# A change to a kernel

A Trainium2 kernel in Tile. Each change is traced through the code before it is run; then its result is given, and at the end why.

## The inputs

From the reference program:

~~~python
kernel_name = 'mk_seq_postln_d1_jaxref_r8_a663a2'
~~~

The reference program's inputs, by name, type and shape:

~~~text
L0_attn_x: float32 [1, 2048, 256]
L0_attn_Wq: float32 [256, 256]
L0_attn_Wkv_down: float32 [256, 64]
L0_attn_Wk_up: float32 [64, 256]
L0_attn_Wv_up: float32 [64, 256]
L0_ffn_gate_w: float32 [16, 256]
L0_ffn_w1: float32 [16, 176, 256]
L0_ffn_w2: float32 [16, 256, 176]
L0_ffn_w3: float32 [16, 176, 256]
L0_ffn_sw1: float32 [352, 256]
L0_ffn_sw2: float32 [256, 352]
L0_ffn_sw3: float32 [352, 256]
~~~

## The kernel

This version passes the check below.

~~~python
from contextlib import ExitStack
import numpy as np
import concourse.bass as bass
import concourse.tile as tile
from concourse import mybir
from concourse._compat import with_exitstack
from concourse.masks import make_identity
F32 = mybir.dt.float32
I32 = mybir.dt.int32
AF = mybir.ActivationFunctionType
ALU = mybir.AluOpType
AX = mybir.AxisListType
PSUM = bass.MemoryType.PSUM
P = 128
S, E = 2048, 256
H, HD, LAT = 16, 16, 64
NOPE, RD = 4, 12
G = 4
PAD = 32
LOW = HD + NOPE
ONE = HD
CH = 512
NCH = S // CH
NEXP, INTER, SHARED = 16, 176, 352
NF = NEXP * INTER
FTOT = NF + SHARED
H1, H2 = 112, INTER - 112
SCH = [(0, P), (P, P), (2 * P, SHARED - 2 * P)]
NSC = len(SCH)
TT = S // P
ROW = E + 2
NBLK = 28
WARM = 3
LAST = 2
OFTEN, SELDOM = 9, 12
DEPTH = 2
SCALE = 0.25
EPS = 1e-5
NEG = -1.0e30
@with_exitstack
def block_kernel(
    ctx: ExitStack,
    tc: tile.TileContext,
    x: bass.AP,
    wq: bass.AP,
    wkd: bass.AP,
    wk: bass.AP,
    wv: bass.AP,
    rope: bass.AP,
    gate: bass.AP,
    w1: bass.AP,
    w3: bass.AP,
    w2: bass.AP,
    out: bass.AP,
):
    nc = tc.nc
    const = ctx.enter_context(tc.tile_pool(name="const", bufs=1))
    ident = const.tile([P, P], F32, tag="ident", name="ident")
    make_identity(nc, ident)
    qmask = const.tile([P, CH], F32, tag="qmask", name="qmask")
    nc.gpsimd.memset(qmask, 0.0)
    nc.gpsimd.affine_select(
        out=qmask, in_=qmask, pattern=[[-1, CH]], base=CH - P, channel_multiplier=1,
        compare_op=ALU.is_ge, fill=NEG,
    )
    eps = const.tile([P, 1], F32, tag="eps", name="eps")
    nc.gpsimd.memset(eps, EPS)
    gw = const.tile([P, 2, NEXP], F32, tag="gw", name="gw")
    rank = const.tile([P, NEXP], F32, tag="rank", name="rank")
    nc.gpsimd.iota(
        rank, pattern=[[-1, NEXP]], base=NEXP, channel_multiplier=0,
        allow_small_or_imprecise_dtypes=True,
    )
    mv = const.tile([P, S // P, 2], F32, tag="mv", name="mv")
    xr = [const.tile([P, 4, ROW], F32, tag=f"xr{c}", name=f"xr{c}") for c in range(NCH)]
    w13 = const.tile([P, 2, NEXP, 2 * INTER], F32, tag="w13", name="w13")
    cs = [const.tile([P, 2, CH], F32, tag=f"cs{c}", name=f"cs{c}") for c in range(3)]
    sw1, sw3, sw2 = (
        cs[c].rearrange("p a n -> p (a n)")[:, : n * m].rearrange("p (n m) -> p n m", m=m)
        for c, n, m in ((0, 2, SHARED), (1, 2, SHARED), (2, NSC, E))
    )
    dram = ctx.enter_context(tc.tile_pool(name="dram", bufs=1, space=bass.MemoryType.DRAM))
    xg = dram.tile([NEXP * S + P, ROW], F32, tag="xg", name="xg")
    yg = dram.tile([2 * S, E], F32, tag="yg", name="yg")
    xT = [const.tile([P, 2, CH], F32, tag=f"xT{c}", name=f"xT{c}") for c in range(NCH)]
    before = const.tile([P, P], F32, tag="before", name="before")
    nc.gpsimd.memset(before, 1.0)
    nc.gpsimd.affine_select(
        out=before, in_=before, pattern=[[1, P]], base=0, channel_multiplier=-1,
        compare_op=ALU.is_gt, fill=0.0,
    )
    ones = const.tile([P, P], F32, tag="ones", name="ones")
    nc.gpsimd.memset(ones, 1.0)
    hot = const.tile([P, 2, TT, NEXP], F32, tag="hot", name="hot")
    gates = const.tile([P, 2, TT], F32, tag="gates", name="gates")
    slot = const.tile([P, 2, TT], I32, tag="slot", name="slot")
    room = const.tile([P, NEXP], F32, tag="room", name="room")
    nc.gpsimd.iota(
        room, pattern=[[S, NEXP]], base=0, channel_multiplier=0,
        allow_small_or_imprecise_dtypes=True,
    )
    fill = const.tile([P, NEXP], F32, tag="fill", name="fill")
    nc.gpsimd.tensor_copy(fill, room)
    rt = ctx.enter_context(tc.tile_pool(name="rt", bufs=2))
    number = const.tile([P, TT + 1], F32, tag="number", name="number")
    nc.gpsimd.iota(
        number, pattern=[[2 * P, TT + 1]], base=0, channel_multiplier=2,
        allow_small_or_imprecise_dtypes=True,
    )
    for c in range(NCH):
        nc.gpsimd.tensor_copy(
            xr[c][:, :, E : E + 1], number[:, 4 * c : 4 * c + 4].unsqueeze(2)
        )
    blank = hot.rearrange("p j t n -> p (j t n)")[:, :ROW]
    nc.gpsimd.memset(blank, 0.0)
    nc.gpsimd.tensor_copy(blank[:, E : E + 1], number[:, TT:])
    def pe(op, *args, **kw):
        tc.keep_in_program_order(op(*args, **kw))
    def matmul(*args, **kw):
        pe(nc.tensor.matmul, *args, **kw)
    def transpose(*args):
        pe(nc.tensor.transpose, *args)
    def inverse_root(var, n, name):
        def tile_(tag, dtype=F32):
            return rt.tile([P, n], dtype, tag=f"{tag}{n}", name=f"{tag}_{name}")
        v, guess, y = tile_("nv"), tile_("ng", I32), tile_("ny", I32)
        nc.vector.tensor_scalar(v, var, EPS, None, ALU.add)
        nc.vector.tensor_scalar(guess, v.bitcast(I32), 1, None, ALU.logical_shift_right)
        nc.vector.tensor_scalar(y, guess, -1.0, float(0x5F3759DF), ALU.mult, ALU.add)
        y = y.bitcast(F32)
        for i in range(3):
            a, b = tile_(f"na{i}"), tile_(f"nb{i}")
            nc.vector.scalar_tensor_tensor(a, y, -0.5, y, ALU.mult, ALU.mult)
            nc.vector.tensor_tensor(a, a, v, ALU.mult)
            nc.vector.scalar_tensor_tensor(b, a, 1.5, y, ALU.add, ALU.mult)
            y = b
        return y
    x1T = xT
    def normed(c):
        rstd = inverse_root(mv[:, 4 * c : 4 * c + 4, 1], 4, f"ln{c}")
        for t in range(4):
            nc.vector.tensor_scalar(
                xr[c][:, t, :E], xr[c][:, t, :E], mv[:, 4 * c + t, 0:1], rstd[:, t : t + 1],
                ALU.subtract, ALU.mult,
            )
    def turned(c, bank):
        for k in range(2):
            pt = bank(f"pt1_{c}_{k}")
            for t in range(4):
                transpose(pt[:, t * P : (t + 1) * P], xr[c][:, t, k * P : (k + 1) * P], ident)
            nc.vector.tensor_copy(x1T[c][:, k, :], pt)
    def choose(c, bank):
        lg = bank(f"lg{c}")[:, : 4 * NEXP].rearrange("p (t n) -> p t n", n=NEXP)
        for t in range(4):
            for k in range(2):
                matmul(
                    lg[:, t, :], lhsT=x1T[c][:, k, t * P : (t + 1) * P], rhs=gw[:, k, :],
                    start=(k == 0), stop=(k == 1),
                )
        def small(tag, last=NEXP):
            return rt.tile([P, 4, last], F32, tag=tag, name=f"{tag}_{c}")
        def wide(a):
            return a.to_broadcast([P, 4, NEXP])
        ranks = rank.unsqueeze(1).to_broadcast([P, 4, NEXP])
        top = small("top", 1)
        nc.vector.tensor_reduce(top[:, :, 0], lg, AX.X, ALU.max)
        pr = small("pr")
        nc.vector.tensor_tensor(pr, lg, wide(top), ALU.subtract)
        nc.scalar.activation(pr, pr, AF.Exp)
        tot = small("tot", 1)
        nc.vector.tensor_reduce(tot[:, :, 0], pr, AX.X, ALU.add)
        nc.vector.reciprocal(tot, tot)
        nc.vector.tensor_tensor(pr, pr, wide(tot), ALU.mult)
        tiles = slice(4 * c, 4 * c + 4)
        def first_of_largest(of, j):
            best = gates[:, j, tiles].unsqueeze(2)
            nc.vector.tensor_reduce(best[:, :, 0], of, AX.X, ALU.max)
            hit = small(f"hit{j}")
            nc.vector.tensor_tensor(hit, of, wide(best), ALU.is_equal)
            nc.vector.tensor_tensor(hit, hit, ranks, ALU.mult)
            at = small(f"at{j}", 1)
            nc.vector.tensor_reduce(at[:, :, 0], hit, AX.X, ALU.max)
            nc.vector.tensor_tensor(hot[:, j, tiles, :], ranks, wide(at), ALU.is_equal)
            return at
        at = first_of_largest(pr, 0)
        nc.gpsimd.tensor_copy(xr[c][:, :, E + 1 : ROW], at)
        rest = small("rest")
        nc.vector.scalar_tensor_tensor(rest, hot[:, 0, tiles, :], -2.0, pr, ALU.mult, ALU.add)
        first_of_largest(rest, 1)
        both = small("both")
        nc.vector.tensor_tensor(both, hot[:, 0, tiles, :], hot[:, 1, tiles, :], ALU.add)
        return both
    def settle(c, bank, both):
        tiles = slice(4 * c, 4 * c + 4)
        pc = bank(f"pc1_{c}")[:, : 8 * NEXP].rearrange("p (a t n) -> p a t n", t=4, n=NEXP)
        every = both.rearrange("p t n -> p (t n)")
        for a, w in enumerate((before, ones)):
            matmul(
                pc[:, a].rearrange("p t n -> p (t n)"), lhsT=w, rhs=every, start=True, stop=True
            )
        base = rt.tile([P, 4, NEXP], F32, tag="base", name=f"base{c}")
        nc.vector.tensor_copy(base[:, 0, :], fill)
        for t in range(3):
            nc.vector.tensor_tensor(base[:, t + 1, :], base[:, t, :], pc[:, 1, t, :], ALU.add)
        nc.vector.tensor_tensor(fill, base[:, 3, :], pc[:, 1, 3, :], ALU.add)
        nc.vector.tensor_tensor(base, base, pc[:, 0], ALU.add)
        of = rt.tile([P, 2, 4, NEXP], F32, tag="of", name=f"of{c}")
        nc.vector.tensor_tensor(
            of, hot[:, :, tiles, :], base.unsqueeze(1).to_broadcast([P, 2, 4, NEXP]), ALU.mult
        )
        place = rt.tile([P, 2, 4], F32, tag="place", name=f"place{c}")
        nc.vector.tensor_reduce(place, of, AX.X, ALU.add)
        nc.vector.tensor_copy(slot[:, :, tiles], place)
    scattered = []
    def disjoint(those, group, put):
        if those:
            tc.declare_no_dep(put, group=group, reason="no two go to the same rows")
        tc.add_to_no_dep_group(group, put)
        those.append(put)
    def wait_for(those, load):
        for put in those:
            tc.add_manual_dep(
                load.ins, put.name,
                mybir.DependencyInfo(mybir.DependencyClass.Sync, mybir.DependencyReason.DATA),
                reason="rows of any scatter",
            )
    def scatter(c, t):
        i = 4 * c + t
        for j in range(2):
            put = nc.gpsimd.indirect_dma_start(
                out=xg[:, :],
                out_offset=bass.IndirectOffsetOnAxis(ap=slot[:, j, i : i + 1], axis=0),
                in_=xr[c][:, t, :], in_offset=None,
            ).ins
            disjoint(scattered, "scatter", put)
    with ExitStack() as att:
        ap1 = att.enter_context(tc.tile_pool(name="ap1", bufs=1))
        kv = att.enter_context(tc.tile_pool(name="kv", bufs=8))
        wk1 = att.enter_context(tc.tile_pool(name="wk1", bufs=1))
        wk2 = att.enter_context(tc.tile_pool(name="wk2", bufs=2))
        wk3 = att.enter_context(tc.tile_pool(name="wk3", bufs=3))
        wkp = att.enter_context(tc.tile_pool(name="wkp", bufs=9))
        ps_sc = att.enter_context(tc.tile_pool(name="ps_sc", bufs=8, space=PSUM))
        wqs = [ap1.tile([P, 2, P], F32, tag=f"wqs{g}", name=f"wqs{g}") for g in range(G)]
        wkds = ap1.tile([P, 2, 2 * LAT], F32, tag="wkds", name="wkds")
        wks = [ap1.tile([P, P], F32, tag=f"wks{g}", name=f"wks{g}") for g in range(G)]
        wvs = ap1.tile([P, G * P], F32, tag="wvs", name="wvs")
        unit = ap1.tile([P, 1], F32, tag="unit", name="unit")
        nc.vector.tensor_reduce(
            unit, ident.rearrange("p (h d) -> p h d", d=PAD)[:, :, ONE], AX.X, ALU.add
        )
        cs.append(ap1.tile([P, 2, CH], F32, tag="cs3", name="cs3"))
        cq = [ap1.tile([P, CH], F32, tag=f"cq{c}", name=f"cq{c}") for c in range(NCH)]
        ckv = [ap1.tile([2 * LAT, CH], F32, tag=f"ckv{c}", name=f"ckv{c}") for c in range(NCH)]
        def load_x(c):
            nc.sync.dma_start(
                out=xr[c][:, :, :E], in_=x[c * CH : (c + 1) * CH, :].rearrange("(t p) e -> p t e", p=P)
            )
        def load_rope(c, queries, queue):
            of = rope[:, :, c * CH : (c + 1) * CH]
            for j in range(4):
                r = PAD * j
                if queries:
                    queue.dma_start(out=cq[c][r : r + LOW], in_=of[:LOW, 0, :])
                    queue.dma_start(out=cq[c][r + LOW : r + PAD], in_=of[NOPE:HD, 1, :])
                else:
                    queue.dma_start(out=cs[c][r : r + LOW], in_=of[:LOW])
                    queue.dma_start(out=cs[c][r + LOW : r + PAD], in_=of[NOPE:HD])
        sines = {}
        def load_weights(g, queue):
            of = slice(g * P, (g + 1) * P)
            for a in range(2):
                queue.dma_start(out=wks[g][a * LAT : (a + 1) * LAT], in_=wk[:LAT, a, of])
            sines[g] = wkp.tile([P, 2, P], F32, tag="pr", name=f"sines{g}")
            for a, to in enumerate((wqs[g], sines[g])):
                queue.dma_start(out=to, in_=wq[:, a, of].rearrange("(k p) m -> p k m", p=P))
        def double(g):
            w = wks[g].rearrange("p (h d) -> p h d", d=PAD)
            nc.gpsimd.tensor_copy(w[:, :, LOW:], w[:, :, NOPE:HD])
            for k in range(2):
                w, o = (
                    a[:, k].rearrange("p (h d) -> p h d", d=PAD) for a in (wqs[g], sines[g])
                )
                nc.gpsimd.tensor_copy(w[:, :, LOW:], o[:, :, NOPE:HD])
        load_x(0)
        for a in range(2):
            nc.scalar.dma_start(
                out=wkds[:, :, a * LAT : (a + 1) * LAT], in_=wkd.rearrange("(k p) l -> p k l", p=P)
            )
        load_weights(0, nc.scalar)
        load_rope(0, False, nc.sync)
        load_x(1)
        load_rope(0, True, nc.scalar)
        double(0)
        for a in range(2):
            nc.sync.dma_start(out=wvs[a * LAT : (a + 1) * LAT], in_=wv[:LAT])
        load_rope(1, False, nc.sync)
        load_rope(1, True, nc.sync)
        load_x(2)
        load_rope(2, False, nc.sync)
        load_rope(2, True, nc.sync)
        load_x(3)
        load_rope(3, False, nc.sync)
        load_rope(3, True, nc.sync)
        for g in range(1, G):
            load_weights(g, nc.sync)
        nc.sync.dma_start(out=gw, in_=gate.rearrange("(k p) n -> p k n", p=P))
        for k in range(2):
            for w, at, o, n in (
                (w1, 0, 0, H1), (w3, H1, H1, H2), (w1, INTER, H1, H2), (w3, INTER + H2, 0, H1),
            ):
                nc.sync.dma_start(
                    out=w13[:, k, :, at : at + n],
                    in_=w[k * P : (k + 1) * P, :NF].rearrange("p (n f) -> p n f", f=INTER)[
                        :, :, o : o + n
                    ],
                )
        def load_shared():
            for j, w in ((0, w1), (1, w3)):
                nc.sync.dma_start(
                    out=(sw1, sw3)[j], in_=w[:, NF:].rearrange("(k p) f -> p k f", p=P)
                )
            for i, (o, m) in enumerate(SCH):
                nc.sync.dma_start(out=sw2[:m, i, :], in_=w2[NF + o : NF + o + m, :])
        for e in range(NEXP):
            nc.sync.dma_start(
                out=xg[e * S : (e + 1) * S, :].rearrange("(r p) e -> p r e", p=P),
                in_=blank.unsqueeze(1).to_broadcast([P, TT, ROW]),
            )
        nc.sync.dma_start(
            out=xg[NEXP * S :, :], in_=blank
        )
        qs, ks, vs, qa, pm, avs = {}, {}, {}, {}, {}, {}
        def bank(name):
            return ps_sc.tile([P, CH], F32, tag="sc", name=name)
        def prologue(c):
            copy = nc.scalar.copy if c else nc.vector.tensor_copy
            for k in range(2):
                pt = bank(f"pt{c}_{k}")
                for t in range(4):
                    transpose(pt[:, t * P : (t + 1) * P], xr[c][:, t, k * P : (k + 1) * P], ident)
                copy(xT[c][:, k, :], pt)
            pc = bank(f"pc{c}")
            for k in range(2):
                matmul(
                    pc, lhsT=wkds[:, k, :], rhs=xT[c][:, k, :], start=(k == 0), stop=(k == 1)
                )
            copy(ckv[c], pc)
        def project_k(g, c):
            tmp = wk1.tile([P, 2, CH], F32, tag="rot", name=f"rot{g}_{c}")
            pk = [bank(f"pk{g}_{c}_{a}") for a in range(2)]
            for a in range(2):
                r = slice(a * LAT, (a + 1) * LAT)
                matmul(
                    pk[a], lhsT=wks[g][r], rhs=ckv[c][r], start=True, stop=True
                )
            nc.vector.scalar_tensor_tensor(
                tmp[:, 0, :], pk[0], unit, cs[c][:, 0, :], ALU.add, ALU.mult
            )
            if (g, c) == (0, 0):
                nc.vector.tensor_tensor(tmp[:, 1, :], pk[1], cs[c][:, 1, :], ALU.mult)
            else:
                nc.scalar.copy(tmp[:, 1, :], pk[1])
                nc.gpsimd.tensor_tensor(tmp[:, 1, :], tmp[:, 1, :], cs[c][:, 1, :], ALU.mult)
            ks[g, c] = kv.tile([P, CH], F32, tag="k", name=f"k{g}_{c}")
            nc.gpsimd.tensor_tensor(ks[g, c], tmp[:, 0, :], tmp[:, 1, :], ALU.add)
        def project_q(g, c):
            pq = bank(f"pq{g}_{c}")
            for k in range(2):
                matmul(
                    pq, lhsT=wqs[g][:, k], rhs=xT[c][:, k, :],
                    start=(k == 0), stop=(k == 1),
                )
            qs[g, c] = wk3.tile([P, CH], F32, tag="q", name=f"q{g}_{c}")
            if (g, c) == (0, 0):
                nc.vector.tensor_tensor(qs[g, c], pq, cq[c], ALU.mult)
            else:
                nc.scalar.copy(qs[g, c], pq)
                nc.gpsimd.tensor_tensor(qs[g, c], qs[g, c], cq[c], ALU.mult)
        def project_v(g, c):
            pv = [bank(f"pv{g}_{c}_{a}") for a in range(2)]
            for b in range(4):
                a = b % 2
                r = slice(a * LAT, (a + 1) * LAT)
                matmul(
                    pv[a][:, (b // 2) * P : (b // 2 + 1) * P],
                    lhsT=ckv[c][r, b * P : (b + 1) * P],
                    rhs=wvs[r, g * P : (g + 1) * P], start=True, stop=True,
                )
            v = kv.tile([P, CH], F32, tag="v", bufs=6, name=f"v{g}_{c}")
            for a in range(2):
                nc.scalar.copy(
                    v.rearrange("p (b a m) -> p b a m", a=2, m=P)[:, :, a, :],
                    pv[a][:, : 2 * P].rearrange("p (b m) -> p b m", m=P),
                )
            nc.gpsimd.memset(v.rearrange("p (h d) -> p h d", d=PAD)[:, :, ONE : ONE + 1], 1.0)
            vs[g, c] = v
        class Maxima:
            def __init__(self, g, c, t, kc):
                self.g, self.c, self.t, self.kc = g, c, t, kc
                self.n = CH if kc < c else (t + 1) * P
                if (g, c) not in pm:
                    pm[g, c] = wk3.tile([P, 4, 4, NCH], F32, tag="pm", name=f"pm{g}_{c}")
            def products(self, heads):
                g, c, t, kc, n = self.g, self.c, self.t, self.kc, self.n
                self.ps = {}
                for j in heads:
                    r = PAD * j
                    self.ps[j] = bank(f"m{g}_{c}_{t}_{kc}_{j}")
                    matmul(
                        self.ps[j][:, :n], lhsT=qs[g, c][r : r + PAD, t * P : (t + 1) * P],
                        rhs=ks[g, kc][r : r + PAD, :n], start=True, stop=True,
                    )
            def reductions(self):
                t, kc, n = self.t, self.kc, self.n
                for j, ps in self.ps.items():
                    to = pm[self.g, self.c][:, t, j, kc : kc + 1]
                    if kc == self.c:
                        nc.vector.tensor_tensor_reduce(
                            out=ps[:, :n], in0=ps[:, :n], in1=qmask[:, CH - n :], scale=1.0,
                            scalar=3.0 * NEG, op0=ALU.add, op1=ALU.max, accum_out=to,
                        )
                    else:
                        nc.vector.tensor_reduce(to, ps, AX.X, ALU.max)
        def negated(g, c):
            nm = wk1.tile([P, 4, 4, PAD], F32, tag="nm", name=f"nm{g}_{c}")
            nc.gpsimd.memset(nm, 0.0)
            nc.vector.tensor_reduce(
                nm[:, :, :, ONE], pm[g, c][:, :, :, : c + 1], AX.X, ALU.max, negate=True
            )
            return nm
        def shift(g, c, nm):
            pn = bank(f"pn{g}_{c}")
            for t in range(4):
                transpose(
                    pn[:, t * P : (t + 1) * P], nm[:, t].rearrange("p h d -> p (h d)"), ident
                )
            qa[g, c] = wk3.tile([P, CH], F32, tag="qa", name=f"qa{g}_{c}")
            nc.vector.tensor_tensor(qa[g, c], qs[g, c], pn, ALU.add)
        class Weighted:
            def __init__(self, g, c, kb, first, last):
                self.g, self.c, self.kb, self.first, self.last = g, c, kb, first, last
                self.n0 = max(0, kb - 4 * c) * P
                self.pr = {}
            def products(self, heads):
                g, c, kb, n0 = self.g, self.c, self.kb, self.n0
                self.ps = {}
                for j in heads:
                    r = PAD * j
                    self.ps[j] = bank(f"s{g}_{c}_{kb}_{j}")
                    matmul(
                        self.ps[j][:, n0:],
                        lhsT=ks[g, kb // 4][r : r + PAD, (kb % 4) * P : (kb % 4 + 1) * P],
                        rhs=qa[g, c][r : r + PAD, n0:], start=True, stop=True,
                    )
            def exponentials(self):
                g, c, kb, n0 = self.g, self.c, self.kb, self.n0
                for j, ps in self.ps.items():
                    pr = wkp.tile([P, CH], F32, tag="pr", name=f"p{g}_{c}_{kb}_{j}")
                    nc.scalar.activation(pr[:, n0:], ps[:, n0:], AF.Exp, scale=SCALE)
                    if kb >= 4 * c:
                        diag = pr[:, n0 : n0 + P]
                        nc.gpsimd.affine_select(
                            out=diag, in_=diag, pattern=[[1, P]], base=0, channel_multiplier=-1,
                            compare_op=ALU.is_ge, fill=0.0,
                        )
                    self.pr[j] = pr
            def values(self, alone):
                g, c, kb, n0 = self.g, self.c, self.kb, self.n0
                pv = bank(f"av{g}_{c}_{kb}")
                for j in range(4):
                    r = PAD * j
                    o = (kb % 4) * P + r
                    matmul(
                        pv[r : r + PAD, n0:], lhsT=vs[g, kb // 4][:, o : o + PAD],
                        rhs=self.pr[j][:, n0:], start=True, stop=True,
                    )
                if self.first:
                    avs[g, c] = wk2.tile([P, CH], F32, tag="avs", name=f"avs{g}_{c}")
                    nc.scalar.copy(avs[g, c], pv)
                    return
                to = avs[g, c][:, n0:]
                if alone:
                    nc.vector.tensor_tensor(to, to, pv[:, n0:], ALU.add)
                else:
                    more = wk2.tile([P, CH], F32, tag="more", name=f"more{g}_{c}_{kb}")
                    nc.scalar.copy(more[:, n0:], pv[:, n0:])
                    nc.gpsimd.tensor_tensor(to, to, more[:, n0:], ALU.add)
        def finish(g, c):
            po = ps_sc.tile([P, 4, 4, PAD], F32, tag="sc", name=f"po{g}_{c}")
            for t in range(4):
                transpose(
                    po[:, t].rearrange("p h d -> p (h d)"), avs[g, c][:, t * P : (t + 1) * P], ident
                )
            rs = wk2.tile([P, 4, 4, 1], F32, tag="rs", name=f"rs{g}_{c}")
            nc.vector.reciprocal(rs, po[:, :, :, ONE : ONE + 1])
            oh = wk2.tile([P, 4, 4, HD], F32, tag="oh", name=f"oh{g}_{c}")
            nc.vector.tensor_tensor(oh, po[:, :, :, :HD], rs.to_broadcast([P, 4, 4, HD]), ALU.mult)
            xg = xr[c][:, :, g * 4 * HD : (g + 1) * 4 * HD]
            adder = nc.vector if g == G - 1 else nc.gpsimd
            adder.tensor_tensor(xg, xg, oh.rearrange("p t h d -> p t (h d)"), ALU.add)
            if g == G - 1:
                for t in range(4):
                    st = wk2.tile([P, 6], F32, tag="st", name=f"st{c}_{t}")
                    nc.vector.bn_stats(st, xr[c][:, t, :E])
                    nc.vector.bn_aggr(mv[:, 4 * c + t, :], st)
        steps = []
        def diagonal_m(g, c):
            return [(g, c, t, c) for t in reversed(range(4))]
        def whole_m(g, c):
            return [(g, c, t, kc) for t in range(4) for kc in range(c)]
        def diagonal_s(g, c):
            return [(g, c, 4 * c + t) for t in range(4)]
        def whole_s(g, c, kcs):
            return [(g, c, 4 * kc + t) for kc in kcs for t in range(4)]
        def spread(whole, diagonal, n):
            out, whole = [], list(whole)
            for d in diagonal:
                out += whole[:n] + [d]
                whole = whole[n:]
            return out + whole
        def add(ms, ss, pattern=None):
            ms, ss = list(ms), list(ss)
            pattern = pattern or "1" * max(len(ms), len(ss))
            for p in pattern:
                steps.append((ms.pop(0) if ms else None, ss.pop(0) if p == "1" else None))
            assert not ms and not ss, (ms, ss)
        add(diagonal_m(0, 0), [], "0000")
        add(whole_m(0, 1), [], "0000")
        add(diagonal_m(0, 1), diagonal_s(0, 0))
        add(whole_m(0, 2), whole_s(0, 1, [0]), "00011011")
        add(diagonal_m(0, 2), diagonal_s(0, 1))
        add(whole_m(0, 3), whole_s(0, 2, [0, 1]), "000111101111")
        add(diagonal_m(0, 3), diagonal_s(0, 2))
        m = whole_m(1, 3)
        add(m[:4], [], "0000")
        add(
            spread(m[4:], diagonal_m(1, 3), 2) + diagonal_m(1, 2),
            spread(whole_s(0, 3, [0, 1, 2]), diagonal_s(0, 3), 2),
        )
        for g in range(1, G):
            add(
                spread(whole_m(g, 2), diagonal_m(g, 1), 2) + whole_m(g, 1),
                spread(whole_s(g, 3, [2, 1, 0]), diagonal_s(g, 3), 2),
            )
            if g + 1 == G:
                add(diagonal_m(g, 2), diagonal_s(g, 0))
                add([], diagonal_s(g, 1) + whole_s(g, 1, [0]))
                add([], whole_s(g, 2, [1, 0]) + diagonal_s(g, 2))
            else:
                m = whole_m(g + 1, 3)
                add(
                    spread(m[:8], diagonal_m(g, 0), 2),
                    spread(whole_s(g, 2, [1, 0]), diagonal_s(g, 2), 2),
                )
                add(
                    spread(m[8:], diagonal_m(g + 1, 3), 1),
                    spread(whole_s(g, 1, [0]), diagonal_s(g, 1), 1),
                )
                add(diagonal_m(g + 1, 0 if g + 2 == G else 2), diagonal_s(g, 0))
        m_first, m_last, s_first, s_last = {}, {}, {}, {}
        for i, (m, s) in enumerate(steps):
            if m:
                m_first.setdefault(m[:2], i)
                m_last[m[:2]] = i
            if s:
                s_first.setdefault(s[:2], i)
                s_last[s[:2]] = i
        at = {}
        chosen = {}
        def put(step, what, *args):
            at.setdefault(step, []).append(lambda: what(*args))
        for step, what, c in (
            (1, project_k, 1), (1, project_q, 1), (3, prologue, 2), (4, project_v, 0),
            (6, project_k, 2), (7, prologue, 3), (9, project_v, 1), (9, project_q, 2),
            (14, project_k, 3), (17, project_q, 3), (19, project_v, 2), (32, project_v, 3),
        ):
            if what is prologue:
                put(step, what, c)
            else:
                put(step, what, 0, c)
        for g in range(1, G):
            i = m_first[g, NCH - 1]
            put(5, double, g)
            for c in range(NCH):
                put(i + (-14, -11, -8, -6)[c], project_k, g, c)
                put(min(i + (32, 24, 13, -3)[c], m_first[g, c] - 3), project_q, g, c)
                put(i + (24, 22, 17, 13)[c], project_v, g, c)
        for (g, c), i in m_last.items():
            def late(i=i, g=g, c=c):
                nm = negated(g, c)
                put(i + 2, shift, g, c, nm)
            put(i, late)
            assert i + 3 <= s_first[g, c]
        for (g, c), i in s_last.items():
            put(i + (4 if g + 1 < G else 2), finish, g, c)
            if g == G - 1:
                put(i + 2, normed, c)
                if c != LAST:
                    put(i + 6, turned, c, bank)
                    put(i + 7, lambda c=c: chosen.update({c: choose(c, bank)}))
                    put(i + 11, lambda c=c: settle(c, bank, chosen[c]))
                    for t in range(4):
                        put(i + 12, scatter, c, t)
        put(s_first[G - 1, 3], load_shared)
        warm = bank("warm")
        for i in range(WARM):
            matmul(warm, lhsT=ones, rhs=qmask, start=True, stop=True)
        prologue(0)
        project_k(0, 0)
        project_q(0, 0)
        prologue(1)
        prior = None
        step = 0
        while step < len(steps) or prior or at:
            m, s = steps[step] if step < len(steps) else (None, None)
            m = m and Maxima(*m)
            s = s and Weighted(*s, step == s_first[s[:2]], step == s_last[s[:2]])
            if m and s:
                for some, others in (((0, 1), (2, 3)), ((2, 3), (0, 1))):
                    s.products(some)
                    m.products(others)
                    s.exponentials()
                    m.reductions()
            elif s:
                s.products(range(4))
                s.exponentials()
            elif m:
                m.products(range(4))
                m.reductions()
            if prior:
                prior.values(alone=not m)
            prior = s
            for what in at.pop(step, ()):
                what()
            step += 1
    fp1 = ctx.enter_context(tc.tile_pool(name="fp1", bufs=1))
    fp2 = ctx.enter_context(tc.tile_pool(name="fp2", bufs=2))
    fp3 = ctx.enter_context(tc.tile_pool(name="fp3", bufs=3))
    fp4 = ctx.enter_context(tc.tile_pool(name="fp4", bufs=4))
    ps_a = ctx.enter_context(tc.tile_pool(name="ps_a", bufs=2, space=PSUM))
    w2r = fp1.tile([P, 2, NEXP, E], F32, tag="w2r", name="w2r")
    parts = ((0, slice(0, H1)), (1, slice(H1, INTER)))
    for j, r, o in ((0, 0, slice(0, H1)), (1, 0, slice(H1, INTER)), (1, H2, slice(0, H1 - H2))):
        nc.sync.dma_start(
            out=w2r[r : r + o.stop - o.start, j],
            in_=w2[:NF, :].rearrange("(n q) e -> q n e", q=INTER)[o],
        )
    hidden_rows = [fp1.tile([P, 2, 2 * P], F32, tag=f"hT{i}", name=f"hT{i}") for i in range(3)]
    for a in hidden_rows:
        nc.gpsimd.memset(a[H2:H1, 1], 0.0)
    blocks = fp1.tile([P, 1], F32, tag="blocks", name="blocks")
    nc.gpsimd.iota(
        blocks, pattern=[[0, 1]], base=0, channel_multiplier=1,
        allow_small_or_imprecise_dtypes=True,
    )
    order = fp1.tile([P, NBLK], F32, tag="order", name="order")
    nc.gpsimd.iota(
        order, pattern=[[1, NBLK]], base=0, channel_multiplier=0,
        allow_small_or_imprecise_dtypes=True,
    )
    upto = fp1.tile([P, NEXP, NEXP], F32, tag="upto", name="upto")
    nc.gpsimd.memset(upto, 1.0)
    nc.gpsimd.affine_select(
        out=upto, in_=upto, pattern=[[1, NEXP], [-1, NEXP]], base=0, channel_multiplier=0,
        compare_op=ALU.is_ge, fill=0.0,
    )
    def spare(name):
        return ps_a.tile([P, CH], F32, tag="t", name=name)
    hs = {}
    def shared_hidden(c, i):
        o, m = SCH[i]
        pss = []
        for w in (sw1, sw3):
            ph = ps_a.tile([P, CH], F32, tag="h", name=f"h{c}_{i}")
            for k in range(2):
                matmul(
                    ph[:m, :], lhsT=w[:, k, o : o + m], rhs=x1T[c][:, k, :],
                    start=(k == 0), stop=(k == 1),
                )
            pss.append(ph)
        u = fp2.tile([P, CH], F32, tag="u", name=f"u{c}_{i}")
        nc.scalar.activation(u[:m, :], pss[0][:m, :], AF.Silu)
        hs[c, i] = fp4.tile([P, CH], F32, tag="h", name=f"sh{c}_{i}")
        nc.vector.tensor_tensor(hs[c, i][:m, :], u[:m, :], pss[1][:m, :], ALU.mult)
    def shared_out(c):
        for half in range(2):
            pz = ps_a.tile([P, 2, E], F32, tag="y", name=f"pz{c}_{half}")
            for t in range(2):
                o = (2 * half + t) * P
                for i, (_, m) in enumerate(SCH):
                    matmul(
                        pz[:, t, :], lhsT=hs[c, i][:m, o : o + P], rhs=sw2[:m, i, :],
                        start=(i == 0), stop=(i == NSC - 1),
                    )
            r = xr[c][:, 2 * half : 2 * half + 2, :E]
            nc.vector.tensor_tensor(r, r, pz, ALU.add)
    def shared(c):
        for i in range(NSC):
            shared_hidden(c, i)
        shared_out(c)
    def table():
        count = fp1.tile([P, NEXP], F32, tag="count", name="count")
        nc.vector.tensor_tensor(count, fill, room, ALU.subtract)
        whole = fp1.tile([P, NEXP], I32, tag="whole", name="whole")
        nc.vector.tensor_scalar(count, count, float(2 * P), float(P - 1), ALU.max, ALU.add)
        nc.vector.tensor_copy(whole, count)
        nc.vector.tensor_scalar(whole, whole, 7, None, ALU.logical_shift_right)
        nb = fp1.tile([P, NEXP], F32, tag="nb", name="nb")
        nc.vector.tensor_scalar(nb, whole, 2.0, None, ALU.subtract)
        ends = fp1.tile([P, NEXP, NEXP], F32, tag="ends", name="ends")
        nc.vector.tensor_tensor(
            ends, upto, nb.unsqueeze(1).to_broadcast([P, NEXP, NEXP]), ALU.mult
        )
        end = fp1.tile([P, NEXP], F32, tag="end", name="end")
        nc.vector.tensor_reduce(end, ends, AX.X, ALU.add)
        past = fp1.tile([P, NEXP], F32, tag="past", name="past")
        nc.vector.tensor_scalar(past, end, blocks, None, ALU.is_le)
        owner = fp1.tile([P, 1], F32, tag="owner", name="owner")
        nc.vector.tensor_reduce(owner, past, AX.X, ALU.add)
        nc.vector.tensor_tensor(past, past, nb, ALU.mult)
        first = fp1.tile([P, 1], F32, tag="first", name="first")
        nc.vector.tensor_reduce(first, past, AX.X, ALU.add)
        nc.vector.tensor_tensor(first, blocks, first, ALU.subtract)
        nc.vector.tensor_scalar(
            first, first, float(S // P - 3), float(P), ALU.min, ALU.mult
        )
        nc.vector.tensor_scalar(first, first, float(2 * P), None, ALU.add)
        nc.vector.scalar_tensor_tensor(first, owner, float(S), first, ALU.mult, ALU.add)
        row = fp1.tile([P, 1], I32, tag="row", name="row")
        nc.vector.tensor_scalar(row, first, float(NEXP * S), None, ALU.min)
        own = fp1.tile([P, 1], I32, tag="own", name="own")
        nc.vector.tensor_scalar(own, owner, float(NEXP - 1), None, ALU.min)
        total = fp1.tile([P, 1], I32, tag="total", name="total")
        nc.vector.tensor_copy(total, end[:, NEXP - 1 :])
        return own, row, end, total
    def keys(end):
        past = fp1.tile([P, NBLK, NEXP], F32, tag="pasts", name="pasts")
        nc.vector.tensor_tensor(
            past, end.unsqueeze(1).to_broadcast([P, NBLK, NEXP]),
            order.unsqueeze(2).to_broadcast([P, NBLK, NEXP]), ALU.is_le,
        )
        key = fp1.tile([P, NBLK], F32, tag="key", name="key")
        nc.vector.tensor_reduce(key, past, AX.X, ALU.add)
        nc.vector.tensor_scalar(key, key, float(NEXP - 1), None, ALU.min)
        nc.vector.tensor_scalar(key, key, -1.0, float(NEXP), ALU.mult, ALU.add)
        return key
    xb, xbT, us, hT, expert = {}, {}, {}, {}, {}
    xb2, xT2, hT2, back = {}, {}, {}, []
    def load_block(b, row):
        r = nc.values_load(
            row[b : b + 1, 0:1], engines=[mybir.EngineType.SP],
            min_val=0, max_val=NEXP * S,
            skip_runtime_bounds_check_because="an expert below their number, a block of its room",
        )
        xb[b] = fp4.tile([P, ROW], F32, tag="xb", name=f"xb{b}")
        load = nc.sync.dma_start(out=xb[b], in_=xg[bass.ds(r, P), :])
        tc.keep_in_program_order(load)
    def load_two(e):
        xb2[e] = fp4.tile([P, 2, ROW], F32, tag="xb2", name=f"xb2_{e}")
        load = nc.sync.dma_start(
            out=xb2[e], in_=xg[e * S : e * S + 2 * P, :].rearrange("(t p) r -> p t r", p=P)
        )
        tc.keep_in_program_order(load)
        if e == 0:
            wait_for(scattered, load)
    def turn_two(e):
        px = ps_a.tile([P, 2, 2, P], F32, tag="t", name=f"px2_{e}")
        for k in range(2):
            for t in range(2):
                transpose(px[:, k, t, :], xb2[e][:, t, k * P : (k + 1) * P], ident)
        xT2[e] = fp3.tile([P, 2, 2 * P], F32, tag="xT2", name=f"xT2_{e}")
        tc.keep_in_program_order(
            nc.vector.tensor_copy(xT2[e], px.rearrange("p k t m -> p k (t m)"))
        )
    def hidden_two(e):
        ab = ps_a.tile([P, 2, 2 * P], F32, tag="h", name=f"ab{e}")
        c = ps_a.tile([P, 2 * P], F32, tag="c", name=f"c{e}")
        for to, o, m in ((ab[:H1, 0], 0, H1), (c, H1, P), (ab[:H1, 1], INTER + H2, H1)):
            for k in range(2):
                matmul(
                    to, lhsT=w13[:, k, e, o : o + m], rhs=xT2[e][:, k, :],
                    start=(k == 0), stop=(k == 1),
                )
        u = fp2.tile([P, 2, 2 * P], F32, tag="u2", name=f"u2_{e}")
        nc.scalar.activation(u[:H1, 0], ab[:H1, 0], AF.Silu)
        nc.scalar.activation(u[:H2, 1], c[H2:], AF.Silu)
        hT2[e] = hidden_rows[e % 3]
        nc.vector.tensor_tensor(hT2[e][:H2, 1], u[:H2, 1], c[:H2], ALU.mult)
        nc.vector.tensor_tensor(hT2[e][:H1, 0], u[:H1, 0], ab[:H1, 1], ALU.mult)
    def output_two(e):
        py = ps_a.tile([P, 2, E], F32, tag="y", name=f"py2_{e}")
        for t in range(2):
            for j in range(2):
                matmul(
                    py[:, t], lhsT=hT2[e][:H1, j, t * P : (t + 1) * P], rhs=w2r[:H1, j, e],
                    start=(j == 0), stop=(j == 1),
                )
        yb = fp3.tile([P, 2, E], F32, tag="yb2", name=f"yb2_{e}")
        nc.scalar.copy(yb, py)
        to = fp3.tile([P, 2, 1], I32, tag="to2", name=f"to2_{e}")
        tc.keep_in_program_order(nc.vector.scalar_tensor_tensor(
            to, xb2[e][:, :, E + 1 : ROW], float(NEXP - e), xb2[e][:, :, E : E + 1],
            ALU.not_equal, ALU.add,
        ))
        for t in range(2):
            send_back(yb[:, t], to[:, t])
    def send_back(yb, to):
        disjoint(
            back, "back",
            nc.gpsimd.indirect_dma_start(
                out=yg[:, :], out_offset=bass.IndirectOffsetOnAxis(ap=to, axis=0),
                in_=yb, in_offset=None, bounds_check=2 * S - 1, oob_is_err=False,
            ).ins,
        )
    def turn(b):
        px = ps_a.tile([P, 2, P], F32, tag="t", name=f"px{b}")
        for k in range(2):
            transpose(px[:, k, :], xb[b][:, k * P : (k + 1) * P], ident)
        xbT[b] = fp3.tile([P, 2, 2 * P], F32, tag="xT2", name=f"xbT{b}")[:, :, :P]
        tc.keep_in_program_order(nc.vector.tensor_copy(xbT[b], px))
    def hidden(b, own):
        expert[b] = nc.values_load(
            own[b : b + 1, 0:1], engines=[mybir.EngineType.PE], min_val=0, max_val=NEXP - 1,
            skip_runtime_bounds_check_because="a count of experts, held below their number",
        )
        ph = ps_a.tile([P, 2 * INTER], F32, tag="h", name=f"ph{b}")
        for k in range(2):
            matmul(
                ph, lhsT=xbT[b][:, k, :],
                rhs=w13[:, k].rearrange("p n f -> p (n f)")[
                    :, bass.ds(expert[b] * (2 * INTER), 2 * INTER)
                ],
                start=(k == 0), stop=(k == 1),
            )
        u = fp2.tile([P, INTER + H2], F32, tag="ru", name=f"ru{b}")
        nc.scalar.activation(u, ph[:, : INTER + H2], AF.Silu)
        us[b] = fp2.tile([P, INTER], F32, tag="rh", name=f"rh{b}")
        nc.vector.tensor_tensor(us[b][:, :H1], u[:, :H1], ph[:, INTER + H2 :], ALU.mult)
        nc.vector.tensor_tensor(us[b][:, H1:], u[:, INTER:], ph[:, H1:INTER], ALU.mult)
    def turn_hidden(b):
        pT = ps_a.tile([P, 2, P], F32, tag="t", name=f"pT{b}")
        hT[b] = hidden_rows[(NEXP + b) % 3][:, :, :P]
        for j, o in parts:
            r = slice(0, o.stop - o.start)
            transpose(pT[r, j, :], us[b][:, o], ident)
            nc.scalar.copy(hT[b][r, j, :], pT[r, j, :])
    def output(b, key):
        py = ps_a.tile([P, E], F32, tag="y", name=f"py{b}")
        for j in range(2):
            matmul(
                py, lhsT=hT[b][:H1, j, :],
                rhs=w2r[:H1, j].rearrange("p n e -> p (n e)")[:, bass.ds(expert[b] * E, E)],
                start=(j == 0), stop=(j == 1),
            )
        yb = fp3.tile([P, 2, E], F32, tag="yb2", name=f"yb{b}")[:, 0]
        nc.scalar.copy(yb, py)
        to = fp3.tile([P, 1], I32, tag="to", name=f"to{b}")
        tc.keep_in_program_order(nc.vector.scalar_tensor_tensor(
            to, xb[b][:, E + 1 : ROW], key[:, b : b + 1], xb[b][:, E : E + 1],
            ALU.not_equal, ALU.add,
        ))
        send_back(yb, to[:, 0:1])
    def fetch(h):
        got = fp4.tile([P, 2, 2, E], F32, tag="got", name=f"got{h}")
        load = nc.sync.dma_start(
            out=got,
            in_=yg[h * 4 * P : (h + 1) * 4 * P, :].rearrange("(t p j) e -> p t j e", p=P, j=2),
        )
        tc.keep_in_program_order(load)
        return got, load
    def combine(h, got):
        m2 = fp2.tile([P, 2, 2], F32, tag="m2", name=f"m2_{h}")
        for t in range(2):
            i = 2 * h + t
            r = xr[i // 4][:, i % 4, :E]
            for j in range(2):
                nc.vector.scalar_tensor_tensor(
                    r, got[:, t, j, :], gates[:, j, i : i + 1], r, ALU.mult, ALU.add
                )
            st = fp2.tile([P, 6], F32, tag="st2", name=f"st2_{i}")
            nc.vector.bn_stats(st, r)
            nc.vector.bn_aggr(m2[:, t, :], st)
        rs = fp2.tile([P, 2, 2], F32, tag="rs2", name=f"rs2_{h}")
        nc.scalar.activation(rs[:, 0, :], m2[:, :, 1], AF.Sqrt, bias=eps)
        nc.vector.reciprocal(rs[:, 0, :], rs[:, 0, :])
        nc.vector.scalar_tensor_tensor(
            rs[:, 1, :], m2[:, :, 0], -1.0, rs[:, 0, :], ALU.mult, ALU.mult
        )
        o = fp3.tile([P, 2, E], F32, tag="o", name=f"o{h}")
        for t in range(2):
            nc.scalar.activation(
                o[:, t, :], xr[h // 2][:, 2 * (h % 2) + t, :E], AF.Identity,
                bias=rs[:, 1, t : t + 1], scale=rs[:, 0, t : t + 1],
            )
        nc.sync.dma_start(
            out=out[h * 2 * P : (h + 1) * 2 * P, :].rearrange("(t p) e -> p t e", p=P), in_=o
        )
    shared_hidden(3, 0)
    shared_hidden(3, 1)
    turned(LAST, spare)
    shared_hidden(3, 2)
    both = choose(LAST, spare)
    shared_out(3)
    shared_hidden(0, 0)
    settle(LAST, spare, both)
    for t in range(4):
        scatter(LAST, t)
    own, row, end, total = table()
    key = keys(end)
    shared_hidden(0, 1)
    shared_hidden(0, 2)
    shared_out(0)
    shared_hidden(1, 0)
    for e in range(4):
        load_two(e)
    def in_turn(first, last, prior=None):
        if not prior:
            turn(first)
            turn(first + 1)
        for b in range(first, last):
            hidden(b, own)
            if b > first:
                output(b - 1, key)
            elif prior:
                prior()
            turn_hidden(b)
            if b + 2 < last:
                turn(b + 2)
            if b + DEPTH + 2 < last:
                load_block(b + DEPTH + 2, row)
        output(last - 1, key)
    blocks_in_all = nc.values_load(
        total[0:1, 0:1], min_val=0, max_val=NBLK,
        skip_runtime_bounds_check_because="the sum of the experts' blocks, NBLK at most",
    )
    with tc.If(blocks_in_all > OFTEN):
        for b in range(OFTEN, SELDOM):
            load_block(b, row)
        in_turn(OFTEN, SELDOM)
        with tc.If(blocks_in_all > SELDOM):
            for b in range(SELDOM, NBLK):
                load_block(b, row)
            in_turn(SELDOM, NBLK)
    turn_two(0)
    turn_two(1)
    for e in range(NEXP):
        hidden_two(e)
        if e:
            output_two(e - 1)
        if e + 2 < NEXP:
            turn_two(e + 2)
        else:
            turn(e + 2 - NEXP)
        if e + 4 < NEXP:
            load_two(e + 4)
        elif e + 4 == NEXP:
            for b in range(DEPTH + 2):
                load_block(b, row)
    in_turn(0, OFTEN, lambda: output_two(NEXP - 1))
    shared_hidden(1, 1)
    shared_hidden(1, 2)
    shared_out(1)
    shared(LAST)
    fetched = {}
    for n, h in enumerate((6, 7, 0, 1, 2, 3, 4, 5)):
        fetched[h], load = fetch(h)
        if n == 0:
            wait_for(back, load)
    for h in fetched:
        combine(h, fetched[h])
def _rope_rows():
    freqs = np.float32(1.0) / np.float32(10000.0) ** (
        np.arange(0, RD, 2, dtype=np.float32) / np.float32(RD)
    )
    emb = np.arange(S, dtype=np.float32)[None, :] * freqs[:, None].astype(np.float32)
    half = RD // 2
    t = np.zeros((PAD, 2, S), np.float32)
    t[:NOPE, 0] = 1.0
    t[ONE, 0] = 1.0
    t[NOPE : NOPE + half, 0] = t[NOPE + half : HD, 0] = np.cos(emb)
    t[NOPE : NOPE + half, 1] = -np.sin(emb)
    t[NOPE + half : HD, 1] = np.sin(emb)
    return t
def _rotation_operands(w, ones_row):
    even = list(range(NOPE, HD, 2))
    odd = list(range(NOPE + 1, HD, 2))
    k = w.shape[0]
    heads = w.reshape(k, H, HD)
    o = np.zeros((k + ones_row, 2, H, PAD), w.dtype)
    o[:k, 0, :, :HD] = heads[:, :, list(range(NOPE)) + even + odd]
    o[:k, 1, :, NOPE:HD] = heads[:, :, odd + even]
    if ones_row:
        o[k, 0, :, ONE] = 1.0
    return o.reshape(k + ones_row, 2, H * PAD)
def kernel(**inputs):
    import concourse.bacc as _bacc
    from concourse.bass_utils import run_bass_kernel_spmd as _run
    a = {k.removeprefix("L0_"): np.asarray(v) for k, v in inputs.items()}
    wv = np.zeros((LAT + 1, H, PAD), np.float32)
    wv[:LAT, :, :HD] = a["attn_Wv_up"].reshape(LAT, H, HD)
    wv[LAT, :, ONE] = 1.0
    arrays = {
        "x": a["attn_x"].reshape(S, E),
        "wq": _rotation_operands(a["attn_Wq"], 0),
        "wkd": a["attn_Wkv_down"],
        "wk": _rotation_operands(a["attn_Wk_up"], 1),
        "wv": wv.reshape(LAT + 1, H * PAD),
        "rope": _rope_rows(),
        "gate": a["ffn_gate_w"].T,
        "w1": np.concatenate([a["ffn_w1"].reshape(NF, E), a["ffn_sw1"]]).T,
        "w3": np.concatenate([a["ffn_w3"].reshape(NF, E), a["ffn_sw3"]]).T,
        "w2": np.concatenate([a["ffn_w2"].transpose(0, 2, 1).reshape(NF, E), a["ffn_sw2"].T]),
    }
    arrays = {f"in_{k}_dram": np.ascontiguousarray(v) for k, v in arrays.items()}
    nc = _bacc.Bacc("TRN2", target_bir_lowering=False, num_devices=1)
    args = [
        nc.dram_tensor(k, v.shape, mybir.dt.from_np(v.dtype), kind="ExternalInput").ap()
        for k, v in arrays.items()
    ]
    args.append(nc.dram_tensor("out_0_dram", (S, E), F32, kind="ExternalOutput").ap())
    with tile.TileContext(nc) as tc:
        block_kernel(tc, *args)
    r = _run(nc, [arrays], core_ids=[0])
    return r.results[0]["out_0_dram"].reshape(1, S, E)
~~~

## The check

Each version is built for the chip and then run in the instruction-level simulator with its race detector on. The run must end, and the outputs must be finite and agree with the reference within bounds. A version can fail by a data race, a semaphore race, a deadlock, NaN or inf, wrong values, a read of memory that it has not written, or a refusal by the build. The simulator fills memory that was never written with NaN and refuses most reads of bytes that still belong to an earlier tile. Tile gives a tile its slot at its first write; tiles of one tag take their slots in the order in which the code first writes them, while other ready work may be reordered; a deadlock over slots is found when the kernel is built.

## Change 1, to the kernel above

~~~diff
--- before.py
+++ after.py
@@ -395,20 +395,28 @@
                 )
             nc.gpsimd.memset(v.rearrange("p (h d) -> p h d", d=PAD)[:, :, ONE : ONE + 1], 1.0)
             vs[g, c] = v
+        def place(unit, j, name, n, n0):
+            if not unit.narrow:
+                return bank(name)[:, n0 : n0 + n]
+            if j % 2 not in unit.two:
+                unit.two[j % 2] = bank(name)
+            o = j // 2 * (CH // 2)
+            return unit.two[j % 2][:, o : o + n]
         class Maxima:
             def __init__(self, g, c, t, kc):
                 self.g, self.c, self.t, self.kc = g, c, t, kc
                 self.n = CH if kc < c else (t + 1) * P
+                self.narrow = self.n <= CH // 2
+                self.ps, self.two = {}, {}
                 if (g, c) not in pm:
                     pm[g, c] = wk3.tile([P, 4, 4, NCH], F32, tag="pm", name=f"pm{g}_{c}")
             def products(self, heads):
                 g, c, t, kc, n = self.g, self.c, self.t, self.kc, self.n
-                self.ps = {}
                 for j in heads:
                     r = PAD * j
-                    self.ps[j] = bank(f"m{g}_{c}_{t}_{kc}_{j}")
+                    self.ps[j] = place(self, j, f"m{g}_{c}_{t}_{kc}_{j}", n, 0)
                     matmul(
-                        self.ps[j][:, :n], lhsT=qs[g, c][r : r + PAD, t * P : (t + 1) * P],
+                        self.ps[j], lhsT=qs[g, c][r : r + PAD, t * P : (t + 1) * P],
                         rhs=ks[g, kc][r : r + PAD, :n], start=True, stop=True,
                     )
             def reductions(self):
@@ -417,11 +425,12 @@
                     to = pm[self.g, self.c][:, t, j, kc : kc + 1]
                     if kc == self.c:
                         nc.vector.tensor_tensor_reduce(
-                            out=ps[:, :n], in0=ps[:, :n], in1=qmask[:, CH - n :], scale=1.0,
+                            out=ps, in0=ps, in1=qmask[:, CH - n :], scale=1.0,
                             scalar=3.0 * NEG, op0=ALU.add, op1=ALU.max, accum_out=to,
                         )
                     else:
                         nc.vector.tensor_reduce(to, ps, AX.X, ALU.max)
+                self.ps = {}
         def negated(g, c):
             nm = wk1.tile([P, 4, 4, PAD], F32, tag="nm", name=f"nm{g}_{c}")
             nc.gpsimd.memset(nm, 0.0)
@@ -441,15 +450,16 @@
             def __init__(self, g, c, kb, first, last):
                 self.g, self.c, self.kb, self.first, self.last = g, c, kb, first, last
                 self.n0 = max(0, kb - 4 * c) * P
+                self.narrow = self.n0 >= CH // 2
+                self.ps, self.two = {}, {}
                 self.pr = {}
             def products(self, heads):
                 g, c, kb, n0 = self.g, self.c, self.kb, self.n0
-                self.ps = {}
                 for j in heads:
                     r = PAD * j
-                    self.ps[j] = bank(f"s{g}_{c}_{kb}_{j}")
+                    self.ps[j] = place(self, j, f"s{g}_{c}_{kb}_{j}", CH - n0, n0)
                     matmul(
-                        self.ps[j][:, n0:],
+                        self.ps[j],
                         lhsT=ks[g, kb // 4][r : r + PAD, (kb % 4) * P : (kb % 4 + 1) * P],
                         rhs=qa[g, c][r : r + PAD, n0:], start=True, stop=True,
                     )
@@ -457,7 +467,7 @@
                 g, c, kb, n0 = self.g, self.c, self.kb, self.n0
                 for j, ps in self.ps.items():
                     pr = wkp.tile([P, CH], F32, tag="pr", name=f"p{g}_{c}_{kb}_{j}")
-                    nc.scalar.activation(pr[:, n0:], ps[:, n0:], AF.Exp, scale=SCALE)
+                    nc.scalar.activation(pr[:, n0:], ps, AF.Exp, scale=SCALE)
                     if kb >= 4 * c:
                         diag = pr[:, n0 : n0 + P]
                         nc.gpsimd.affine_select(
@@ -465,6 +475,7 @@
                             compare_op=ALU.is_ge, fill=0.0,
                         )
                     self.pr[j] = pr
+                self.ps = {}
             def values(self, alone):
                 g, c, kb, n0 = self.g, self.c, self.kb, self.n0
                 pv = bank(f"av{g}_{c}_{kb}")
@@ -620,6 +631,8 @@
                 for some, others in (((0, 1), (2, 3)), ((2, 3), (0, 1))):
                     s.products(some)
                     m.products(others)
+                    if others == (2, 3) and (s.narrow or m.narrow):
+                        continue
                     s.exponentials()
                     m.reductions()
             elif s:
~~~

### Trace

1. The hunks, in order.
- New helper `place(unit, j, name, n, n0)`: a wide unit gets its own bank per head. A narrow unit gets one bank per `j % 2`, with the half chosen by `j // 2 * (CH // 2)`. Pool `ps_sc`, tag "sc", 8 slots.
- `Maxima.__init__`: adds `narrow` (n <= 256), `ps` and `two`.
- `Maxima.products`: `ps[j]` is now an already sliced view.
- `Maxima.reductions`: uses `ps` unsliced and empties `self.ps` afterwards.
- `Weighted.__init__`: adds `narrow` (n0 >= 256), `ps` and `two`.
- `Weighted.products` and `exponentials`: the same view change, and `ps` is emptied at the end.
- Step loop: when either unit is narrow, the first pair's readers are deferred until after the second pair.

2. Names. Does the new function `place` collide with `place = rt.tile(...)` in `settle`? That assignment makes a local of `settle`, so neither sees the other. The parameter `unit` hides the tile `unit` only inside the helper, and `project_k` still closes over the tile. Closed.

3. Shapes. Maxima at t=1 has n=256: views 0:256 and 256:512. At t=0, n=128: 0:128 and 256:384. Weighted with n0=256 has n=256, and with n0=384 has n=128. The output width equals `rhs=qa[g, c][r : r + PAD, n0:]` and `pr[:, n0:]`. The mask operand `qmask[:, CH - n :]` is n wide. For wide units `bank(name)[:, n0 : n0 + n]` is the old slice. Every matmul output stays inside one 2 KiB bank. Closed.

4. Deferred readers. For s narrow and m wide, the loop emits s0 s1 m2 m3, `continue`, s2 s3 m0 m1, then all exponentials and all reductions. `s.ps` holds 0,1,2,3 and `m.ps` holds 2,3,0,1, so each head is read once. With neither narrow, the readers run after each pair and `self.ps = {}` prevents a second read. `self.pr` is filled for all four heads before `values`, which runs one step later. Closed.

5. Slots. Could holding more banks deadlock? A mixed step holds at most 2 (narrow) + 4 (wide) = 6 of 8 before its readers, and 4 when both are narrow. Earlier tiles free their banks through readers already emitted. For "pr", prior's four and this step's four are 8 of `bufs=9`, as many as were held at the end of a step before. Closed.

6. Start flags in a shared bank. Head 2's `start=True` clears the written bits of the whole bank, head 0's half included. Does head 0 lose data? The Trainium skill's PSUM page says only bits are cleared, not bytes, and each head is a single `start=True, stop=True` matmul with nothing added later. Values survive. Closed.

7. Readers against writers in the shared bank. ScalarE reads s banks and VectorE reads and rewrites m banks. In the lone branch `m.products(range(4))` precedes `m.reductions()`, and in the paired branch the `continue` puts the readers after both pairs. Tile tracks a bank as one resource across two engines, so PE against ACT or DVE is waited for. Closed for those pairs; PE against PE remains.

8. PE against PE. Which matmuls now share a bank? `two[0]` takes heads 0 and 2, and `two[1]` takes heads 1 and 3. Their operands are `qs[g, c][r : r + PAD, ...]` and `ks[g, kc][r : r + PAD, :n]` with r = 32*j, K=32. So head 0 uses array rows 0–31 and head 2 rows 64–95, which are different row tiles. Each output has M=128, hence all four quadrants of the bank.

9. First trip on paper. `add(diagonal_m(0, 0), [], "0000")` gives steps 0..3 with t = 3,2,1,0 and no s.
- Steps 0 and 1: n=512 and 384, wide, four banks.
- Step 2: t=1, n=256, narrow, through `m.products(range(4))`. PE gets head 0 (rows 0–31, bank A columns 0:256), head 1 (rows 32–63, bank B 0:256), head 2 (rows 64–95, bank A 256:512) and head 3 (rows 96–127, bank B 256:512).
- Step 3 does the same with n=128.

10. Does anything keep head 2 from writing bank A while head 0 still does? Program order is kept by `tc.keep_in_program_order`. The Trainium skill's tensor-engine page says row-tiled matmuls run concurrently, starting about 4 ns apart, though they start and end in order. Head 1 in between takes other rows and another bank, so it occupies nothing head 2 needs. Head 0 streams 256 columns, far longer than two issue gaps. The two streams overlap in time.

11. Is that overlap allowed? The Trainium skill's PSUM page says different row tiles cannot access the same bank at the same time, that software must synchronise them, and that two such writes of one tiling mode in one bank × quadrant raise the collision. Tile gives two TensorE instructions queue order only, which does not suffice across row tiles; each row tile needs its own PSUM tile. No semaphore lies between heads 0 and 2. The suspicion stands.

12. Do the unchanged lines share banks in this way? `project_v` uses `pv[a]` with `a = b % 2` fixing both the row half and the bank, so each bank sees one row tile. `project_k` has `pk[a]` likewise. `values` packs four heads in one bank, but by output partitions `pv[r : r + PAD]` with K=128: column tiles in different quadrants. The old products had one bank per head. So the changed products alone mix row tiles.

13. Paired steps. Order: s0 s1 m2 m3 s2 s3 m0 m1. Here s2 shares its bank with s0, but m2 uses rows 64–95 in between and must stream through them first. With in-order ends, s0 has ended by the time m2 ends, so these are less exposed. The bare case is the lone one: steps 2 and 3, and the lone s steps of `add([], diagonal_s(g, 1) + ...)` with n0 = 256 and 384, where `s.products(range(4))` runs heads 0..3 back to back.

14. Weighing. Names, shapes, slots, flags and cross-engine order all close. What remains is two unordered TensorE writes from row tiles 0 and 64 into one bank, first met at step 2 of the attention loop, for (g, c, t) = (0, 0, 1). Packing by `j % 2` leaves one matmul between the partners, which orders nothing. The forecast is a PSUM bank conflict, reported as a data race. The remaining doubt is whether the simulator's detector treats row tiles as concurrent; if it does not, the values would be right and the version would pass.

Verdict before the run: it fails with a data race (chance of passing: 24 in 100).

### Result

The version failed with a data race.

~~~text
PsumBankConflict: PSUM bank conflict (core 0): PE WRITE(m0_0_1_0_0_367) and the earlier PE WRITE(m0_0_1_0_0_367) both use PSUM bank 3, partitions 0-31, and nothing orders them: the earlier instruction is PE instruction #40 and engine PE is only synchronized with PE instructions through #32. PSUM collision: two Tensor Engine matmuls from different row tiles (stationary operands at SBUF partitions 0 and 64, tiling mode 32x128) write the same PSUM bank quadrant (partitions 0-127 and 0-127) without ordering. The PE array runs different row tiles of one tiling mode concurrently; on trn2 this is NRT error 1004 (PSUM_COLLISION) at 4 or more fp32 columns per matmul and silently wrong sums at 1-2 columns.
Prior Instruction I-368 :  PE Matmult wait:S[DVE_49]>=12 out=[dt.float32@m0_0_1_0_0_367_set:[[512, 128], [1, 256]]] in=[dt.float32@k0_0_303_set:[[512, 32], [1, 256]], dt.float32@q0_0_308_set+128:[[512, 32], [1, 128]]] start_tensor_calc=True stop_tensor_calc=True tile_size=(32, 128) tile_position=(0, 0) 
Current Instruction I-371 :  PE Matmult out=[dt.float32@m0_0_1_0_0_367_set+256:[[512, 128], [1, 256]]] in=[dt.float32@k0_0_303_set+32768:[[512, 32], [1, 256]], dt.float32@q0_0_308_set+32896:[[512, 32], [1, 128]]] start_tensor_calc=True stop_tensor_calc=True tile_size=(32, 128) tile_position=(64, 0)  update:S[PE_49]+=3
~~~

## Trying a fix

Step 11 found this fault. I-368 is head 0 of m0_0_1_0_0_367 (row tile 0), I-371 head 2 (row tile 64, offset 256), both in bank 3. The second pair has to wait for the first pair's readers, in lone steps and in mixed steps alike.

~~~diff
--- before.py
+++ after.py
@@ -632,14 +632,14 @@
                     s.products(some)
                     m.products(others)
-                    if others == (2, 3) and (s.narrow or m.narrow):
-                        continue
                     s.exponentials()
                     m.reductions()
             elif s:
-                s.products(range(4))
-                s.exponentials()
+                for some in ((0, 1), (2, 3)):
+                    s.products(some)
+                    s.exponentials()
             elif m:
-                m.products(range(4))
-                m.reductions()
+                for some in ((0, 1), (2, 3)):
+                    m.products(some)
+                    m.reductions()
             if prior:
                 prior.values(alone=not m)
~~~

Each bank's first head is read by ScalarE or VectorE before its second head is written. Tile makes that write wait for the other engine's read of the bank, and the read already waited for the first matmul. Packing stays. At most six of eight banks and eight of nine "pr" slots are held. The remaining risk is that Tile draws no wait for disjoint columns of one bank, or a second fault hidden behind the first. Chance of passing: 88 in 100.

The patched version passed the check.

The pass bears out that TensorE's waits for the reads of ScalarE and VectorE cure the fault in the simulator; the patched version was not run on a chip. Packing stays. Given up is the deferral of readers in mixed steps, which no run tested alone; lone steps now also read after each pair instead of after all four products. "At most six of eight banks" is false: a step of two wide units writes eight banks, four of them after the first readers. No other printed place needs mending.

## Why change 1 failed

The rule is the one that step 11 cites: different row tiles of one tiling mode may not write one bank × quadrant at the same time, and software must order them, disjoint columns or not. Before the change each head had a PSUM tile of its own, so no two row tiles met in a live bank. A run on a chip would be exposed too: the message names error 1004 at four or more fp32 columns, far fewer than these matmuls write.

The trace in hindsight. The forecast was right, and for the right cause. Steps 8 to 11 decided it, and step 9 picked the exact place. The result settles step 14's doubt whether the detector "treats row tiles as concurrent": it does. Step 13's view that paired steps are "less exposed" stays open, since the failing run stopped at the first lone narrow step and the patched version orders the paired steps as well. Step 13's list of lone narrow steps is incomplete: the last two steps of `add([], whole_s(g, 2, [1, 0]) + diagonal_s(g, 2))` are lone and narrow too. Step 11's "each row tile needs its own PSUM tile" is too strict: the patched version passes with two row tiles in one PSUM tile and a wait between them. The trace named no second fault, and the pass of the patched version shows none in the lines that it keeps.

To carry over. When matmuls of one tiling mode with K of 64 or less are packed into one PSUM bank and quadrant, compare the start partitions of their stationary operands: different row tiles need separate PSUM tiles or a wait or an explicit drain between them, even where the columns are disjoint and the queue is in order. A reader on another engine between the two writes can supply that wait.
